# A change to a kernel

A Trainium2 kernel in raw Bass. Each change is traced through the code before it is run; then its result is given, and at the end why.

## The inputs

From the reference program:

~~~python
kernel_name = 'mk_perceiver_d2_seqx_r4_64f019'
~~~

The reference program's inputs, by name, type and shape:

~~~text
x: float32 [16, 64, 256]
ctx_1024: float32 [16, 256, 256]
mask_BxS2_ik0: int32 [16, 256]
L0_xattn_ln_l_w: float32 [256]
L0_xattn_ln_l_b: float32 [256]
L0_xattn_ln_c_w: float32 [256]
L0_xattn_ln_c_b: float32 [256]
L0_xattn_Wq: float32 [256, 1024]
L0_xattn_Wkv: float32 [256, 2048]
L0_xattn_Wo: float32 [1024, 256]
L0_xattn_bo: float32 [256]
L0_attn_wq: float32 [256, 64]
L0_attn_bq: float32 [64]
L0_attn_wqc: float32 [64, 128]
L0_attn_bqc: float32 [128]
L0_attn_wqr: float32 [256, 128]
L0_attn_bqr: float32 [128]
L0_attn_wkv: float32 [256, 64]
L0_attn_bkv: float32 [64]
L0_attn_wkr: float32 [256, 128]
L0_attn_bkr: float32 [128]
L0_attn_wkc: float32 [64, 128]
L0_attn_bkc: float32 [128]
L0_attn_wv: float32 [64, 256]
L0_attn_bv: float32 [256]
L0_attn_wo: float32 [256, 256]
L0_attn_bo: float32 [256]
L0_ffn_ln1_g: float32 [256]
L0_ffn_ln1_b: float32 [256]
L0_ffn_ln2_g: float32 [256]
L0_ffn_ln2_b: float32 [256]
L0_ffn_Wq: float32 [256, 256]
L0_ffn_Wk: float32 [256, 256]
L0_ffn_Wv: float32 [256, 256]
L0_ffn_Wo: float32 [256, 256]
L0_ffn_Wg: float32 [256, 8]
L0_ffn_W1: float32 [8, 256, 1024]
L0_ffn_b1: float32 [8, 1024]
L0_ffn_W2: float32 [8, 1024, 256]
L0_ffn_b2: float32 [8, 256]
L1_xattn_Wq: float32 [256, 256]
L1_xattn_bq: float32 [256]
L1_xattn_Wk: float32 [256, 256]
L1_xattn_bk: float32 [256]
L1_xattn_Wv: float32 [256, 256]
L1_xattn_bv: float32 [256]
L1_xattn_Wo: float32 [256, 256]
L1_xattn_bo: float32 [256]
L1_attn_W_Q: float32 [256, 256]
L1_attn_W_K: float32 [256, 256]
L1_attn_W_V: float32 [256, 256]
L1_attn_W_O: float32 [256, 256]
L1_ffn_k0: bool [512, 1024]
L1_ffn_k1: bool [1024, 1024]
L1_ffn_k2: bool [1024, 256]
L1_ffn_s0: float32 []
L1_ffn_s1: float32 []
L1_ffn_s2: float32 []
~~~

## The kernel

This version passes the check below. Parts that the changes do not touch are left out, as marked.

~~~python
from contextlib import ExitStack
import numpy as np
import concourse.bass as bass
from concourse import mybir
F32 = mybir.dt.float32
F32R = mybir.dt.float32r
BF16 = mybir.dt.bfloat16
U8 = mybir.dt.uint8
U32 = mybir.dt.uint32
I32 = mybir.dt.int32
ALU = mybir.AluOpType
ACT = mybir.ActivationFunctionType
AX_X = mybir.AxisListType.X
P = 128
B, N, D, S = 16, 64, 256, 256
T = B * N // P
KD = D // P
H = 16
INNER = 1024
VW = 66
XVW = 18
E, F = 8, 1024
FT = F // P
BT = 256
# ... lines 25 to 36 left out
def build(nc, a, out):
    with ExitStack() as ctx:
        at = [(nc.sbuf_base + 31) // 32 * 32]
        def sb(name, shape, dt=F32):
            size = int(np.prod(shape[1:])) * (1 if dt == U8 else 2 if dt == BF16 else 4)
            here = at[0]
            at[0] += (size + 31) // 32 * 32
            assert at[0] <= nc.sbuf_usable_end, (name, at[0])
            return nc.alloc_sbuf_tensor_at(name, shape, dt, offset=here)
        def sem(name):
            return ctx.enter_context(nc.semaphore(name))
        ps = ctx.enter_context(nc.psum_tensor("ps", [P, 8, 512], F32))
# ... lines 49 to 52 left out
        ident = cst[:, C_IDENT:C_IDENT + P]
# ... lines 54 to 87 left out
        def vec(name, i=0):
            at0, _ = COLS[name]
            return col[:, at0 + i:at0 + i + 1]
# ... lines 91 to 117 left out
        before = sb("before", [P, P], BF16)
# ... lines 119 to 150 left out
        class SB:
            hT = sb("sa_hT", [P, KD, P])
# ... lines 153 to 161 left out
            rinv = sb("sa_rinv", [P, H])
# ... lines 163 to 168 left out
        ffs = sb("ffs", [P, 2])
# ... lines 170 to 177 left out
        xT_hi = [sb(f"moe_xT_hi{i}", [P, KD, BT], F32R) for i in range(2)]
# ... lines 179 to 191 left out
        xT = sb("moe_xT", [P, KD, BT])
# ... lines 193 to 198 left out
        ffw0 = sb("ffw0", [P, KD, F], F32R)
        ffw1 = sb("ffw1", [P, FT, F], F32R)
# ... lines 201 to 215 left out
            rinv = sb("x1rinv", [P, H])
            att = sb("x1att", [P, D])
            attT = sb("x1attT", [P, KD, P])
            pT = sb("x1pT", [P, 2, 2, 4, 2, P])
        at[0] = mark2
# ... lines 221 to 228 stand in the diff
        ld = {k: sem("ld_" + k) for k in ("x", "rest", "const", "x0q", "x0k", "x0v", "x0o", "mla", "sq0", "sq1", "xw", "pad", "wg", "b2", "zero")}
        ld_ctx = [[sem(f"ld_ctx{l}{i}") for i in range(2)] for l in range(2)]
        ld_e = [sem(f"ld_e{i}") for i in range(2)]
        ld_ff = sem("ld_ff")
        ld_xg = [sem(f"ld_xg{i}") for i in range(2)]
# ... lines 234 to 242 left out
        rn_stats, rn_aggr, rn_eps, rn_twice, rn_rstd, rn_done = (sem(k) for k in ("rn_stats", "rn_aggr", "rn_eps", "rn_twice", "rn_rstd", "rn_done"))
        stored = sem("stored")
        block = ctx.enter_context(nc.Block())
        def ln_first(dve, srcs):
            dve.sem_inc(dve_go, 1)
            for i, src in enumerate(srcs):
                nc.vector.bn_stats(ln_st[:, i, :], src)
        def ln_statistics(dve, srcs, idx, done=0):
            dve.sem_inc(dve_go, 1)
# ... lines 252 to 255 left out
            dve.sem_inc(dve_go, 1)
# ... lines 257 to 269 left out
        ROW_BASE = {k: i * T for i, k in enumerate(("mla", "ffn", "moe", "x1", "attn", "mlp"))}
# ... lines 271 to 276 left out
        SPANS = ((0, 2 * T), (2 * T, 3 * T))
# ... lines 278 to 292 left out
        for _n in range(-2, 2 * T + 2):
# ... lines 294 to 296 left out
        def row_statistics(dve, src, s, idx):
            dve.wait_ge(rn_rstd, idx + 1)
            dve.sem_inc(dve_go, 1)
            nc.vector.bn_stats(rn_st[:, s, :], src).then_inc(rn_stats, 1)
            dve.wait_ge(rn_stats, idx + 1)
            dve.sem_inc(dve_go, 1)
            nc.vector.bn_aggr(rn_cur[:, s, :], rn_st[:, s, :]).then_inc(rn_aggr, 1)
        def row_rstd(pool, t, s, phase, idx):
# ... lines 305 to 309 left out
            if phase != "ffn":
                pool.sem_inc(pool_go, 1)
# ... lines 312 to 320 left out
            nc.gpsimd.tensor_tensor(rn_rs2[:, one], rs2, rs, ALU.mult).then_inc(rn_rstd, 1)
        def row_apply(dve, t, src, dsts, phase):
            idx, one = ROWS[phase, t], bass.ds(t, 1)
            dve.wait_ge(rn_rstd, idx + 3)
            for dst, rs in zip(dsts, (rn_rs, rn_rs2)):
                last = nc.vector.tensor_scalar(dst, src, rn_mean[:, one], rs[:, one], ALU.subtract, ALU.mult)
            last.then_inc(rn_done, 1)
        class Ring:
            def __init__(self, banks, fills, by_dve, fill, by_act_sem, by_dve_sem, more_by_dve=()):
# ... lines 330 to 336 left out
            def bank(self, t, k):
                return self.banks[self.at[t, k] % len(self.banks)]
            def wait_emptied(self, eng, t, k):
                eng.wait_ge(*self.emptied[self.at[t, k]])
            def wait_filled(self, eng, t, k):
                eng.wait_ge(self.fill, self.at[t, k] + 1)
            def wait_free(self, pe, t, k):
                n = self.at[t, k] - len(self.banks)
                if n >= 0:
                    pe.wait_ge(*self.emptied[n])
        class SA:
            fill = sem("sa_fill")
            by_act = sem("sa_by_act")
            by_dve = sem("sa_by_dve")
# ... lines 351 to 362 left out
            rinv = sem("sa_rinv")
            x_bias = sem("sa_x_bias")
            x_done = sem("sa_x_done")
        class C0:
            fill, by_act, by_dve = SA.fill, SA.by_act, SA.by_dve
# ... lines 368 to 373 left out
            scores = sem("c0_scores")
            exp = sem("c0_exp")
            clip = sem("c0_clip")
            pv = sem("c0_pv")
# ... lines 378 to 381 left out
        FILLS = [(("x0", 0), k) for k in ("cT0", "cT1", "lat", "q0", "q1") + tuple(f"K{i}" for i in range(4)) + tuple(f"A{g}{par}" for g in range(4) for par in range(2))]
        for t in range(T):
# ... lines 384 to 387 left out
            if nxt:
                FILLS += [(("x0", t + 1), k) for k in ("q0", "q1")] + [(("x0", t), "T0")]
                FILLS += [(("x0", t + 1), f"A{g}{par}") for g in range(3) for par in range(2)] + [(("x0", t + 1), "v0"), (("x0", t), "T1")]
                FILLS += [(("x0", t + 1), f"A3{par}") for par in range(2)] + [(("x0", t), "y")]
            else:
                FILLS += [(0, "hT"), (("x0", t), "T0"), (0, "lat"), (0, "rope"), (0, "qkc"), (0, "v"), (("x0", t), "T1"), (1, "hT"), (("x0", t), "y")]
        X1_FILLS = [(("x1", 0), k) for k in ("cT0", "cT1", "k0", "k1", "v0", "v1", "lat", "q")]
        for t in range(T - 1):
            X1_FILLS += [(("x1", t - 1), "pv")] * (t > 0) + [(("x1", t + 1), "cT0"), (("x1", t + 1), "cT1"), (("x1", t), "neg0")]
# ... lines 397 to 399 left out
        _lo = 2 * T
        X1_FILLS += [(("x1", T - 2), "pv"), (_lo, "hT"), (("x1", T - 1), "neg0"), (("x1", T - 2), "T"), (_lo, "k"), (_lo, "q"), (("x1", T - 1), "neg1"),
                     (_lo, "v"), (_lo + 1, "hT"), (("x1", T - 2), "y"), (_lo + 1, "k"), (_lo + 1, "q"), (("x1", T - 1), "pv"), (("x1", T - 1), "T"),
                     (_lo + 1, "v"), (("x1", T - 1), "y"), (_lo + 2, "hT")]
        for _lo, _hi in SPANS:
            if _lo:
                FILLS += X1_FILLS
            for _n in range(_lo - (0 if _lo else 1), _hi + (1 if _lo else 4)):
                def _at(m, *kinds):
# ... lines 409 to 423 stand in the diff
            RS.wait_emptied(eng, ("x0", t), k)
        def wait_filled(eng, t, k):
            RS.wait_filled(eng, ("x0", t), k)
        def wait_bank(pe, t, k):
            RS.wait_free(pe, ("x0", t), k)
        S_BANK, PV_BANK = (4, 5), 6
        def pe_x0(pe):
            g = X0
            def fill_cT(t, i):
# ... lines 433 to 435 left out
                dst = bank_of(t, f"cT{i}")
                for tok in range(4):
                    last = nc.tensor.transpose(dst[:, tok * P:tok * P + P], g.cn[:, tok, i * P:i * P + P], ident)
                last.then_inc(C0.fill, 1)
            def fill_lat(t):
                wait_bank(pe, t, "lat")
                dst = bank_of(t, "lat")
                for i in range(KD):
                    last = nc.tensor.transpose(dst[:, i * P:i * P + P], g.lat[:, i * P:i * P + P], ident)
                last.then_inc(C0.fill, 1)
            def fill_q(t, i):
# ... lines 447 to 451 left out
                dst = bank_of(t, f"q{i}")
# ... lines 453 to 457 left out
                last.then_inc(C0.fill, 1)
            def fill_K(i):
# ... lines 460 to 462 left out
                dst = bank_of(0, f"K{i}")
# ... lines 464 to 467 left out
                last.then_inc(C0.fill, 1)
            def fill_A(t, gr):
# ... lines 470 to 479 left out
                for j in range(4):
                    for par in range(2):
# ... lines 482 to 484 left out
                        if j == 3:
                            last.then_inc(C0.fill, 1)
            def fill_v(t, i):
                tok, half = i // 2, i % 2
                if i == 0:
                    pe.wait_ge(C0.cT_lo, t + 1)
                    if t == 0:
                        pe.wait_ge(C0.w_lo, KD)
                wait_bank(pe, t, f"v{i}")
                dst = bank_of(t, f"v{i}")
                hi, lo = g.cT_hi[t % 2], g.cT_lo[t % 2]
                for k in range(KD):
                    for n, (m, w) in enumerate(((hi, g.wv_hi), (hi, g.wv_lo), (lo, g.wv_hi))):
                        last = nc.tensor.matmul(dst, m[:, k, tok * P:tok * P + P], w[:, k, half * 512:half * 512 + 512],
                                                start=(k == 0 and n == 0), stop=(k == KD - 1 and n == 2))
                last.then_inc(C0.fill, 1)
            def scores(t, u):
                pg, b, kt = u // 4, u // 2 % 2, u % 2
                if u % 4 == 0:
                    for gr in (2 * pg, 2 * pg + 1):
                        wait_emptied(pe, t, f"A{gr}1")
                if 8 * t + u > 1:
                    pe.wait_ge(C0.exp, 8 * t + u - 1)
                hi, lo = g.cT_hi[t % 2], g.cT_lo[t % 2]
                keys = slice((2 * b + kt) * P, (2 * b + kt) * P + P)
                for k in range(KD):
                    for n, (w, m) in enumerate(((hi, g.A_hi), (hi, g.A_lo), (lo, g.A_hi))):
                        last = nc.tensor.matmul(ps[:, S_BANK[u % 2], :], w[:, k, keys], m[:, k, b, pg, :, :, :].rearrange("p a j n -> p (a j n)"),
                                                start=(k == 0 and n == 0), stop=(k == KD - 1 and n == 2))
                last.then_inc(C0.scores, 1)
# ... lines 515 to 531 left out
            def fill_T(t, pg):
                pe.wait_ge(C0.att, 2 * t + pg + 1)
                wait_bank(pe, t, f"T{pg}")
                dst = bank_of(t, f"T{pg}")
                for j in range(4):
                    last = nc.tensor.transpose(dst[:, j * P:j * P + P], g.att[:, 4 * pg + j, :], ident)
                last.then_inc(C0.fill, 1)
            def fill_y(t):
                if t == 0:
                    pe.wait_ge(ld["x0o"], 16)
                wait_emptied(pe, t, "T0")
                wait_emptied(pe, t, "T1")
                wait_bank(pe, t, "y")
                for k in range(8):
                    last = nc.tensor.matmul(bank_of(t, "y")[:, 0:D], g.attT[:, k, :], g.wo[:, k, :], start=(k == 0), stop=(k == 7))
                last.then_inc(C0.fill, 1)
# ... lines 548 to 662 left out
        def dve_x0(dve):
            g = X0
            def norm(t, part):
# ... lines 666 to 705 left out
            def attend(t, pg):
                n = 2 * t + pg
                dve.wait_ge(C0.pv, n + 1)
                pv = ps[:, PV_BANK:PV_BANK + 2, 0:4 * VW].rearrange("p a (j d) -> p a j d", j=4)
# ... lines 710 to 790 left out
        class C1:
            fill, by_act, by_dve = SA.fill, SA.by_act, SA.by_dve
# ... lines 793 to 806 left out
            def bank(t, k):
                return RS.bank(("x1", t), k)
            def wait_emptied(eng, t, k):
                RS.wait_emptied(eng, ("x1", t), k)
            def wait_filled(eng, t, k):
                RS.wait_filled(eng, ("x1", t), k)
            def wait_free(pe, t, k):
                RS.wait_free(pe, ("x1", t), k)
        Q1 = ps[:, 4:8, :]
        def pe_x1(pe):
# ... lines 817 to 850 left out
            def fill_v(t, i):
                R1.wait_free(pe, t, f"v{i}")
                for j in range(2):
                    tok = 2 * i + j
                    for k in range(KD):
                        for n, (m, w) in enumerate(((g.cT_hi, g.w_hi), (g.cT_hi, g.w_lo), (g.cT_lo, g.w_hi))):
                            last = nc.tensor.matmul(R1.bank(t, f"v{i}")[:, j * D:j * D + D], m[:, k, tok * P:tok * P + P], w[:, k, 1, :],
                                                    start=(k == 0 and n == 0), stop=(k == KD - 1 and n == 2))
                last.then_inc(C1.fill, 1)
# ... lines 860 to 866 left out
            def scores(t, b):
# ... lines 868 to 887 left out
            def exponents(t, b):
# ... lines 889 to 902 left out
            def fill_pv(t):
# ... lines 904 to 913 left out
                            last = nc.tensor.matmul(R1.bank(t, "pv")[64 * b:64 * b + 64, hd * XVW:hd * XVW + XVW],
                                                    g.pT[:, b, kt, r, hf, par * N:par * N + N], g.v[t % 2][:, 2 * b + kt, hd, :],
                                                    start=(kt == 0), stop=(kt == 1), skip_group_check=True)
                last.then_inc(C1.fill, 1)
            def fill_T(t):
                R1.wait_emptied(pe, t, "pv")
                R1.wait_free(pe, t, "T")
                for i in range(KD):
                    last = nc.tensor.transpose(R1.bank(t, "T")[:, i * P:i * P + P], g.att[:, i * P:i * P + P], ident)
                last.then_inc(C1.fill, 1)
            def fill_y(t):
                R1.wait_emptied(pe, t, "T")
                R1.wait_free(pe, t, "y")
                for k in range(KD):
                    last = nc.tensor.matmul(R1.bank(t, "y")[:, 0:D], g.attT[:, k, :], xw[:, k, 3, :], start=(k == 0), stop=(k == KD - 1))
                last.then_inc(C1.fill, 1)
# ... lines 930 to 1012 left out
        def dve_x1(dve):
# ... lines 1014 to 1017 left out
            def norm(t):
                if t > 0:
                    R1.wait_filled(dve, t - 1, "lat")
                row_apply(dve, t, x[:, t, :], [h[:, :]], "x1")
# ... lines 1022 to 1046 left out
            def attend(t):
# ... lines 1048 to 1050 left out
                pv = R1.bank(t, "pv")[:, 0:H * XVW].rearrange("p (h d) -> p h d", h=H)
# ... lines 1052 to 1107 left out
        def pe_self(pe, span, last):
            lo, hi = SPANS[span]
# ... lines 1110 to 1116 left out
                    last = nc.tensor.transpose(RS.bank(n, "hT")[:, k * P:k * P + P], h[:, k * P:k * P + P], ident)
# ... lines 1118 to 1137 left out
            def fill_qk(n, what):
                if what == "k":
                    RS.wait_emptied(pe, n, "hT")
                RS.wait_free(pe, n, what)
                for i in range(KD):
                    for k in range(KD):
                        last = nc.tensor.matmul(RS.bank(n, what)[:, i * P:i * P + P], square(n)[:, k, "qk".index(what), i * P:i * P + P], g.hT[:, k, :],
                                                start=(k == 0), stop=(k == 1))
                last.then_inc(SA.fill, 1)
            def fill_v(n):
                RS.wait_free(pe, n, "v")
                if ITEMS[n][0] == "mla":
                    last = nc.tensor.matmul(RS.bank(n, "v")[:, 0:D], g.cqkvT[:, :], w_mlac[:, 2 * P:2 * P + D], start=True, stop=True)
                else:
                    for k in range(KD):
                        last = nc.tensor.matmul(RS.bank(n, "v")[:, 0:D], g.hT[:, k, :], square(n)[:, k, 2, :], start=(k == 0), stop=(k == 1))
                last.then_inc(SA.fill, 1)
            def scores(n):
# ... lines 1156 to 1186 left out
            def exponents(n):
# ... lines 1188 to 1207 left out
            def fill_pv(n, hf):
# ... lines 1209 to 1217 left out
                        last = nc.tensor.matmul(RS.bank(n, "pv")[rows_b, hd * XVW:hd * XVW + XVW], g.pT[rows_b, r, at_p:at_p + N], g.v[n % 3][rows_b, hd, :],
                                                start=True, stop=True, skip_group_check=True)
                if hf == 1:
                    last.then_inc(SA.fill, 1)
            def fill_T(n):
                RS.wait_emptied(pe, n, "pv")
                RS.wait_free(pe, n, "T")
                for k in range(KD):
                    last = nc.tensor.transpose(RS.bank(n, "T")[:, k * P:k * P + P], g.att[:, k * P:k * P + P], ident)
                last.then_inc(SA.fill, 1)
            def fill_y(n):
                RS.wait_emptied(pe, n, "T")
                RS.wait_free(pe, n, "y")
                for k in range(KD):
                    w = w_mlao[:, k, :] if ITEMS[n][0] == "mla" else square(n)[:, k, 3, :]
                    last = nc.tensor.matmul(RS.bank(n, "y")[:, 0:D], g.attT[:, k, :], w, start=(k == 0), stop=(k == 1))
                last.then_inc(SA.fill, 1)
            def fill_mT(n):
                pe.wait_ge(rn_done, ROW_APPLIED["moe", n])
# ... lines 1237 to 1239 left out
                last.then_inc(SA.fill, 1)
            def fill_router(n):
# ... lines 1242 to 1245 left out
                last.then_inc(SA.fill, 1)
            def fill_rank(n):
# ... lines 1248 to 1250 left out
                dst = RS.bank(n, "rank")
# ... lines 1252 to 1254 left out
                nc.tensor.matmul(dst[:, E:2 * E], ones[:, :], picked_to[:, t, :], start=True, stop=True, skip_group_check=True).then_inc(SA.fill, 1)
            pe.wait_ge(SA.ready, span + 1)
# ... lines 1257 to 1273 left out
            else:
# ... lines 1275 to 1283 left out
                fill_qk(lo, "k")
                fill_qk(lo, "q")
                x1_neg(t, 1)
                x1_exponents(t, 0)
                fill_v(lo)
# ... lines 1289 to 1291 left out
                fill_qk(lo + 1, "k")
                fill_qk(lo + 1, "q")
                x1_pv(t)
                scores(lo)
                x1_T(t)
                fill_v(lo + 1)
                x1_y(t)
                fill_hT(lo + 2)
            for n in range(lo - (1, 0)[span], hi + (4, 1)[span]):
# ... lines 1301 to 1306 stand in the diff
                        scores(n + 1)
                    fill_rope(n + 2)
                    if back:
                        fill_pv(n - 1, 0)
                    fill_qkc(n + 2)
                    if back:
                        fill_pv(n - 1, 1)
                else:
                    if ahead:
                        scores(n + 1)
                    if front:
                        fill_qk(n + 2, "k")
                    if back:
                        fill_pv(n - 1, 0)
                    if front:
                        fill_qk(n + 2, "q")
                    if back:
                        fill_pv(n - 1, 1)
                if routed(span, n - 3):
# ... lines 1326 to 1340 left out
        def act_self(act, span, last):
            lo, hi = SPANS[span]
            g = SB
            def hT(n):
                RS.wait_filled(act, n, "hT")
# ... lines 1346 to 1351 left out
                last.then_inc(SA.by_act, 1)
            def lat(n):
                RS.wait_filled(act, n, "lat")
                nc.scalar.activation(g.cqkvT[:, :], RS.bank(n, "lat")[:, 0:P], ACT.Gelu, bias=vec("bqkv")).then_inc(SA.by_act, 1)
            def qkc(n):
# ... lines 1357 to 1361 left out
                nc.scalar.activation(g.kT[n % 3][:, 0, :], bank[:, P:2 * P], ACT.Gelu, bias=vec("bkc")).then_inc(SA.by_act, 1)
# ... lines 1363 to 1367 left out
            def q(n):
                RS.wait_filled(act, n, "q")
                for par in range(2):
                    last = nc.scalar.activation(g.qbd[n % 3][:, :, :, par, :], RS.bank(n, "q")[:, 0:D].rearrange("p (k b n) -> p k b n", k=2, b=2), ACT.Copy,
                                                scale=par_of[:, par:par + 1])
                last.then_inc(SA.by_act, 1)
            def v(n):
                RS.wait_filled(act, n, "v")
                nc.scalar.activation(g.v[n % 3][:, :, 0:16], RS.bank(n, "v")[:, 0:D].rearrange("p (h d) -> p h d", h=H), ACT.Copy).then_inc(SA.by_act, 1)
            def neg(n):
                RS.wait_filled(act, n, "neg")
                nc.scalar.activation(g.negT[:, :], RS.bank(n, "neg")[:, 0:N].bitcast(BF16), ACT.Copy).then_inc(SA.by_act, 1)
            def exps(n):
                act.wait_ge(SA.e_ps, n + 1)
                nc.scalar.activation(g.pT[:, :, :], QS[:, :, 0:D], ACT.Exp, scale=0.25).then_inc(SA.exp, 1)
            def attT(n):
# ... lines 1384 to 1390 left out
                last.then_inc(SA.by_act, 1)
            def mT(n):
# ... lines 1393 to 1395 left out
                last.then_inc(SA.by_act, 1)
# ... lines 1397 to 1404 left out
            else:
# ... lines 1406 to 1408 left out
                hT(lo)
# ... lines 1410 to 1415 left out
                hT(lo + 1)
                x1_exps(t, 1)
                q(lo + 1)
                x1_attT(t)
                v(lo + 1)
                hT(lo + 2)
            for n in range(lo - (1, 0)[span], hi + (2, 1)[span]):
# ... lines 1423 to 1428 stand in the diff
                    rope(n + 2)
                    nc.scalar.activation(exp_next[:, :], eps[:, 0:1], ACT.Exp)
                elif front:
                    q(n + 2)
                    v(n + 2)
                if back:
                    attT(n - 1)
                if here:
                    exps(n)
                if n + 3 < hi:
                    hT(n + 3)
                if routed(span, n - 2):
# ... lines 1441 to 1450 stand in the diff
            def norm(n):
                stage, t = ITEMS[n]
                if n > lo:
                    RS.wait_filled(dve, n - 1, "hT")
                row_apply(dve, t, x[:, t, :], [u[:, t, :], h[:, :]] if stage == "ffn" else [h[:, :]], stage)
            def rotate(n):
                RS.wait_filled(dve, n, "rope")
                cos, sin = cst[:, C_COS:C_COS + P], cst[:, C_SIN:C_SIN + P]
                for i, (bias, tab) in enumerate((("bqr", cos), ("bqs", sin), ("bkr", cos), ("bks", sin))):
                    last = nc.vector.scalar_tensor_tensor(g.rope[:, i, :], RS.bank(n, "rope")[:, i * P:i * P + P], vec(bias), tab, ALU.add, ALU.mult)
                last.then_inc(SA.by_dve, 1)
# ... lines 1462 to 1464 left out
            def v(n):
                RS.wait_filled(dve, n, "v")
                nc.vector.tensor_copy(g.v[n % 3][:, :, 0:16], RS.bank(n, "v")[:, 0:D].rearrange("p (h d) -> p h d", h=H)).then_inc(SA.by_dve, 1)
            def k(n):
                RS.wait_filled(dve, n, "k")
                nc.vector.tensor_copy(g.kT[n % 3][:, :, :], RS.bank(n, "k")[:, 0:D].rearrange("p (k n) -> p k n", k=KD)).then_inc(SA.by_dve, 1)
            def maximum(n):
# ... lines 1472 to 1476 left out
                nc.vector.tensor_scalar(g.neg[:, :, 0:4], g.max[:, :, :], -1.0, None, ALU.mult).then_inc(SA.neg_hi, 1)
                dve.wait_ge(SA.neg_hi, n + 1)
                nc.vector.scalar_tensor_tensor(g.neg[:, :, 4:8], g.max[:, :, :], -1.0, g.neg[:, :, 0:4], ALU.mult, ALU.subtract).then_inc(SA.neg, 1)
            def attend(n):
                RS.wait_filled(dve, n, "pv")
                if n > lo:
                    RS.wait_filled(dve, n - 1, "T")
                pv = RS.bank(n, "pv")[:, 0:H * XVW].rearrange("p (h d) -> p h d", h=H)
                nc.vector.reciprocal(g.rinv[:, :], pv[:, :, 16]).then_inc(SA.rinv, 1)
                dve.wait_ge(SA.rinv, n + 1)
                nc.vector.tensor_tensor(g.att[:, :].rearrange("p (h d) -> p h d", h=H), pv[:, :, 0:16],
                                        g.rinv[:, :].rearrange("p (h o) -> p h o", o=1).broadcast_to((P, H, 16)), ALU.mult).then_inc(SA.by_dve, 1)
            def residual(n):
                stage, t = ITEMS[n]
                dst = u[:, t, :] if stage == "ffn" else x[:, t, :]
# ... lines 1492 to 1494 left out
                nc.vector.tensor_tensor(dst, RS.bank(n, "y")[:, 0:D], dst, ALU.add).then_inc(SA.by_dve, 1)
                RS.wait_emptied(dve, n, "y")
                idx = ROWS[NEXT[stage], t]
                row_statistics(dve, dst, idx % 2, idx)
            def moe_norm(n):
                t = ITEMS[n][1]
                dve.wait_ge(SA.x_done, t + 1)
                row_apply(dve, t, u[:, t, :], [u[:, t, :]], "moe")
# ... lines 1503 to 1505 left out
            if span == 1:
                R1.wait_filled(dve, T - 1, "lat")
            norm(lo)
            dve.wait_ge(SA.ready, span + 1)
            if span == 0:
                x0_attend, x0_attT, x0_residual = last
                rotate(lo)
                x0_attend(T - 1, 1)
                v(lo)
                norm(lo + 1)
# ... lines 1516 to 1521 stand in the diff
                x1_attend(t - 1)
                x1_maximum(t, 1)
                norm(lo + 1)
                k(lo)
                x1_residual(t - 1)
                k(lo + 1)
                x1_attend(t)
                maximum(lo)
                norm(lo + 2)
# ... lines 1531 to 1544 stand in the diff
                    v(n + 2)
                if n + 3 < hi:
                    norm(n + 3)
                if routed(span, n - 2):
                    moe_norm(n - 2)
                if back:
                    residual(n - 1)
                if routed(span, n - 3):
# ... lines 1553 to 1560 stand in the diff
                t = ITEMS[n][1]
                pool.wait_ge(rn_done, ROW_APPLIED[n])
                nc.gpsimd.tensor_tensor(x[:, t, :], x[:, t, :], rows[:, 1, :], ALU.add).then_inc(SA.x_bias, 1)
            def add_u(n):
                t = ITEMS[n][1]
                RS.wait_emptied(pool, n, "y")
                pool.sem_inc(pool_go, 1)
                nc.gpsimd.tensor_tensor(x[:, t, :], x[:, t, :], u[:, t, :], ALU.add).then_inc(SA.x_done, 1)
            def scatter(n):
# ... lines 1570 to 1573 left out
                pool.wait_ge(rn_done, ROW_APPLIED["moe", n])
                for i in range(2):
                    nc.gpsimd.indirect_dma_start(moe_in, bass.IndirectOffsetOnAxis(slot[:, 2 * t + i:2 * t + i + 1], 0), u[:, t, :], None).then_inc(MO.spread, 16)
            if span == 0:
# ... lines 1578 to 1594 left out
        class MO:
# ... lines 1596 to 1611 left out
            xT_ps = sem("mo_xT_ps")
            xT = sem("mo_xT")
            xT_hi = sem("mo_xT_hi")
# ... lines 1615 to 1617 left out
            hi = sem("mo_hi")
            split = sem("mo_split")
# ... lines 1620 to 1636 left out
        def route_start(dve):
# ... lines 1638 to 1641 left out
            nc.vector.tensor_scalar(block_off[:, :], iota, float(BT), None, ALU.mult).then_inc(MO.route, 1)
            nc.vector.tensor_scalar(end_slot[:, :], iota, float(BT), float(BT), ALU.mult, ALU.add).then_inc(MO.route, 1)
# ... lines 1644 to 1715 left out
        def expert_part(b, i):
            s = b % 2
            hi, lo, w, sl = ((ew1_hi, ew1_lo, ew1, slice(i, i + 1)), (ew2_hi, ew2_lo, ew2, slice(4 * i - 8, 4 * i - 4)))[i // 2]
            return hi[s][:, sl, :], lo[s][:, sl, :], w[s][:, sl, :]
        def expert_upper(act, b, i):
            hi, lo, w = expert_part(b, i)
# ... lines 1722 to 1725 left out
        def expert_lower(dve, b, i):
            hi, lo, w = expert_part(b, i)
            dve.wait_ge(MO.w_hi, 4 * b + i + 1)
            nc.vector.tensor_tensor(lo, w, hi.bitcast(F32), ALU.subtract).then_inc(MO.w_lo_dve, 1)
        def expert_lower_pool(pool, b, i):
            hi, lo, w = expert_part(b, i)
            pool.wait_ge(MO.w_hi, 4 * b + i + 1)
            nc.gpsimd.tensor_tensor(lo, w, hi.bitcast(F32), ALU.subtract).then_inc(MO.w_lo_pool, 1)
        def pe_moe(pe):
# ... lines 1735 to 1751 left out
            def rows_T(b):
                pe.wait_ge(ld_xg[b % 2], 16 * (b // 2) + 16)
                if b > 0:
                    pe.wait_ge(MO.xT, b)
                for c in range(2):
                    for k in range(KD):
                        last = nc.tensor.transpose(ps[:, XT_BANK, k * BT + c * P:k * BT + c * P + P], xg[b % 2][:, c, k * P:k * P + P], ident)
                last.then_inc(MO.xT_ps, 1)
# ... lines 1760 to 1802 left out
        def act_moe(act):
# ... lines 1804 to 1808 left out
            def rows_T(b):
                act.wait_ge(MO.xT_ps, b + 1)
                if b > 0:
                    act.wait_ge(MO.xT_lo, b)
                for k in range(KD):
                    last = nc.scalar.activation(xT[:, k, :], ps[:, XT_BANK, k * BT:k * BT + BT], ACT.Identity,
                                                bias=vec("ln2_b", k), scale=vec("ln2_g", k))
                last.then_inc(MO.xT, 1)
# ... lines 1817 to 1854 left out
        def dve_moe(dve):
# ... lines 1856 to 1892 left out
            def rows_T(b):
                dve.wait_ge(MO.xT, b + 1)
                if b > 1:
                    dve.wait_ge(MO.h_ps, NP * (b - 1))
                nc.vector.tensor_copy(xT_hi[b % 2][:, :, :], xT[:, :, :]).then_inc(MO.xT_hi, 1)
                dve.wait_ge(MO.xT_hi, b + 1)
                nc.vector.tensor_tensor(xT_lo[b % 2][:, :, :], xT[:, :, :], xT_hi[b % 2][:, :, :].bitcast(F32), ALU.subtract).then_inc(MO.xT_lo, 1)
            def hidden(n):
# ... lines 1901 to 1903 left out
                nc.vector.tensor_copy(eh_hi[n % 3][:, :], eh[n % 3][:, :]).then_inc(MO.hi, 1)
                dve.wait_ge(MO.hi, n + 1)
                nc.vector.tensor_tensor(eh_lo[n % 3][:, :], eh[n % 3][:, :], eh_hi[n % 3][:, :].bitcast(F32), ALU.subtract).then_inc(MO.split, 1)
# ... lines 1907 to 1909 left out
            for n in range(NP * NB):
# ... lines 1911 to 1921 left out
                if n in (NP, 3 * NP):
# ... lines 1923 to 1927 left out
                    nc.vector.tensor_scalar(padneg[:, 8 * i:8 * i + 8, :], maskrow[:, :, :], 0.0, NEG, ALU.is_equal, ALU.mult).then_inc(MO.pad, 1)
# ... lines 1929 to 1935 left out
        def moe_combine(dve, t, idx):
# ... lines 1937 to 1939 left out
            nc.vector.scalar_tensor_tensor(x[:, t, :], yg[t % 4][:, 0, :], gw[:, t, 0:1], x[:, t, :], ALU.mult, ALU.add).then_inc(MO.added, 1)
            dve.wait_ge(MO.added, 2 * t + 1)
            nc.vector.scalar_tensor_tensor(x[:, t, :], yg[t % 4][:, 1, :], gw[:, t, 1:2], x[:, t, :], ALU.mult, ALU.add).then_inc(MO.added, 1)
# ... lines 1943 to 1959 left out
        class FF:
            w0 = sem("ff_w0")
            w = sem("ff_w")
            scale = sem("ff_scale")
            xT_ps = sem("ff_xT_ps")
            xT_hi = sem("ff_xT_hi")
            xT = sem("ff_xT")
            r_ps = sem("ff_r_ps")
            r_free = sem("ff_r_free")
            h_free = sem("ff_h_free")
            hi = sem("ff_hi")
            hi_odd = sem("ff_hi_odd")
            split = sem("ff_split")
            y_ps = sem("ff_y_ps")
            y_free = sem("ff_y_free")
        def dve_ff_weights(dve, i):
            dve.wait_ge(ld_ff, 48)
            nc.vector.tensor_tensor(ffw0[:, i, :], raw0[:, i, :], raw0[:, KD + i, :], ALU.subtract).then_inc(FF.w0, 1)
        def act_ff_weights(act, t):
            act.wait_ge(ld_ff, 48)
# ... lines 1980 to 2012 stand in the diff
                        if i == 0:
                            pe.wait_ge(FF.split, 16 * c + 8 + k + 1)
                        for part in range(2):
                            last = nc.tensor.matmul(ps[:, 6 + i % 2, 0:D], f1[part][:, k, i * P:i * P + P], ffw2[:, k, :],
# ... lines 2017 to 2084 stand in the diff
                    nc.vector.scalar_tensor_tensor(x[:, t, :], ps[:, 6 + i % 2, 0:D], vec("s2"), x[:, t, :], ALU.mult, ALU.add).then_inc(FF.y_free, 1)
        @block.sync
        def _(sp):
            def whole(dst, src, s):
                sp.dma_start(dst, src).then_inc(s, 16)
            def weight(name):
# ... lines 2091 to 2139 left out
            def rows_of(b):
                if b > 1:
                    sp.wait_ge(MO.xT_ps, b - 1)
# ... lines 2143 to 2289 left out
~~~

## The check

Each version is built for the chip and then run in the instruction-level simulator with its race detector on. The run must end, and the outputs must be finite and agree with the reference within bounds. A version can fail by a data race, a semaphore race, a deadlock, NaN or inf, wrong values, a read of memory that it has not written, or a refusal by the build. The simulator fills memory that was never written with NaN and refuses most reads of bytes that still belong to an earlier tile. The race detector takes semaphore waits and drains, with what follows from them, as order. Queue order serves between TensorE's matmuls and transposes, except in the row-tile case below; on another engine it does not order a compute instruction's write after an earlier compute instruction's read, whatever the distance. It also counts as data races, when nothing orders them, two engines on one PSUM bank and 32-partition quadrant, reads included; two matmuls from different row tiles of one tiling mode into one bank and quadrant; and two Pool instructions in which different Q7 cores both read or both write the same 16 partitions, the cores being counted from each operand's start partition. A wait on an engine's compute instruction covers its earlier compute instructions. Most reads of SBUF or PSUM bytes last written under another tensor's name are refused, padding included.

## Change 1, to the kernel above

~~~diff
--- before.py
+++ after.py
@@ -221,8 +221,8 @@
         fxT = [sb(f"fxT{i}", [P, KD, 512], F32R) for i in range(2)]
         fn = [h, sb("fn1", [P, D])]
         fh = [sb(f"fh{i}", [P, 512]) for i in range(2)]
+        f0 = [sb(f"f0_{i}", [P, FT, 512], F32R) for i in range(2)]
         raw_at = at[0]
-        f0 = [sb(f"f0_{i}", [P, FT, 512], F32R) for i in range(2)]
         f1 = [sb("f1_0", [P, FT, 512], F32R), nc.alloc_sbuf_tensor_at("f1_1", [P, FT, 512], F32R, offset=h1_at)]
         raw0, raw1, raw2 = (nc.alloc_sbuf_tensor_at(f"ffraw{i}", [P, k, n], U8, offset=raw_at + o)
                             for i, (k, n, o) in enumerate(((2 * KD, F, 0), (FT, F, 2 * KD * F), (FT, D, (2 * KD + FT) * F))))
@@ -409,15 +409,26 @@
                     return [(m, k) for k in kinds if _lo <= m < _hi]
                 def _routed(m, k):
                     return [(m, k)] if routed(_lo, m) else []
+                def _ff(kind, *which):
+                    return [(("ff", t), kind) for t in which] if _lo else []
                 FILLS += _at(_n, "neg")
+                if _lo and _n >= _hi - 3:
+                    if _n == _hi - 3:
+                        FILLS += _at(_n + 2, "k") + _ff("T", 0, 1) + _at(_n + 2, "q") + _at(_n - 1, "pv") + _at(_n + 2, "v") + _at(_n - 1, "T", "y") + _ff("T", 2, 3)
+                    else:
+                        f = 3 * (_n - _hi + 2)
+                        FILLS += _ff("h", f, f + 1) + _at(_n - 1, "pv") + _ff("h", *range(f + 2, min(f + 3, FT))) + _at(_n - 1, "T", "y")
+                    continue
                 FILLS += _at(_n + 2, *(("lat", "rope", "qkc") if is_mla(_n + 2) else ("k", "q"))) + _at(_n - 1, "pv")
                 FILLS += _routed(_n - 3, "router") + _at(_n + 2, "v") + _at(_n - 1, "T", "y")
                 FILLS += _at(_n + 3, "hT") + _routed(_n - 2, "mT") + _routed(_n - 3, "rank")
         _more = [(n, "v") for n, (k, _) in enumerate(ITEMS) if k == "mla"] + [(n, k) for n, k in FILLS if k[0] == "A"]
+        _more += [(("ff", t), "T") for t in range(4)]
         _more += [(("x1", t), k) for t in range(T) for k in ("cT0", "q", "k1")]
         RS = Ring([ps[:, i, :] for i in range(4)], FILLS, ("cT1", "q1", "K1", "K3", "v1", "v3", "v5", "v7", "T1", "rope", "k", "pv", "y", "router", "rank"),
                   SA.fill, SA.by_act, SA.by_dve, _more)
         QS = ps[:, 4:8, :]
+        last_fill = [max(n for n in range(len(FILLS)) if n % 4 == i) for i in range(4)]
         def bank_of(t, k):
             return RS.bank(("x0", t), k)
         def wait_emptied(eng, t, k):
@@ -1301,6 +1312,33 @@
                 here, ahead, front, back = lo <= n < hi, lo <= n + 1 < hi, n + 2 < hi, lo <= n - 1 < hi
                 if here:
                     fill_neg(n)
+                if span == 1 and n >= hi - 3:
+                    f = 3 * (n - hi + 2)
+                    if ahead:
+                        scores(n + 1)
+                    if n == hi - 3:
+                        fill_qk(n + 2, "k")
+                        ff_rows(pe, 0)
+                        ff_rows(pe, 1)
+                        fill_pv(n - 1, 0)
+                        fill_qk(n + 2, "q")
+                        fill_pv(n - 1, 1)
+                        fill_v(n + 2)
+                    else:
+                        ff_hidden(pe, f)
+                        fill_pv(n - 1, 0)
+                        ff_hidden(pe, f + 1)
+                        fill_pv(n - 1, 1)
+                        if f + 2 < FT:
+                            ff_hidden(pe, f + 2)
+                    fill_T(n - 1)
+                    if here:
+                        exponents(n)
+                    fill_y(n - 1)
+                    if n == hi - 3:
+                        ff_rows(pe, 2)
+                        ff_rows(pe, 3)
+                    continue
                 if is_mla(n + 2):
                     fill_lat(n + 2)
                     if ahead:
@@ -1423,6 +1461,13 @@
                 here, front, back = lo <= n < hi, n + 2 < hi, lo <= n - 1 < hi
                 if here:
                     neg(n)
+                if span == 1 and n == hi - 3:
+                    ff_upper(act, 0)
+                    ff_upper(act, 1)
+                if span == 1 and n > hi - 3:
+                    f = 3 * (n - hi + 2)
+                    for i in range(f, min(f + 3, FT)):
+                        ff_relu(act, i)
                 if is_mla(n + 2):
                     lat(n + 2)
                     qkc(n + 2)
@@ -1441,10 +1486,12 @@
                     mT(n - 2)
                 if span == 0 and 2 <= n < 10:
                     expert_upper(act, (n - 2) // 4, (n - 2) % 4)
-                if span == 1 and n > lo + 1:
-                    act_ff_weights(act, n - 2 - lo)
-                if n == hi and span == 1:
-                    act_ff_weights(act, FT - 1)
+                if span == 1 and n == hi - 3:
+                    ff_upper(act, 2)
+                    ff_upper(act, 3)
+                if span == 1 and lo + 2 <= n < lo + 6:
+                    for i in range(2):
+                        act_ff_weights(act, 2 * (n - lo - 2) + i)
         def dve_self(dve, span, last):
             lo, hi = SPANS[span]
             g = SB
@@ -1516,6 +1563,7 @@
                 x0_attT(T - 1)
                 x0_residual(T - 1)
             else:
+                dve_ff_start(dve)
                 x1_maximum, x1_attend, x1_residual = last
                 t = T - 1
                 x1_maximum(t, 0)
@@ -1531,14 +1579,29 @@
                 x1_residual(t)
             for n in range(lo - (1, 0)[span], hi + (4, 1)[span]):
                 ahead, front, back = lo <= n + 1 < hi, n + 2 < hi, lo <= n - 1 < hi
+                if span == 1 and n == hi - 3:
+                    ff_norm(dve, 0)
+                    ff_norm(dve, 1)
                 if ahead:
                     maximum(n + 1)
+                if span == 1 and n > hi - 3:
+                    ff_split(dve, 3 * (n - hi + 2))
                 if is_mla(n + 2):
                     rotate(n + 2)
                 elif front:
                     k(n + 2)
+                if span == 1 and n == hi - 3:
+                    ff_lower(dve, 0)
+                    ff_lower(dve, 1)
                 if back:
                     attend(n - 1)
+                if span == 1 and n == hi - 3:
+                    ff_norm(dve, 2)
+                    ff_norm(dve, 3)
+                if span == 1 and n > hi - 3:
+                    f = 3 * (n - hi + 2)
+                    for i in range(f + 1, min(f + 3, FT)):
+                        ff_split(dve, i)
                 if routed(span, n - 4) or routed(span, n - 3):
                     route_slot_top(dve, n - 4 if routed(span, n - 4) else None, n - 3 if routed(span, n - 3) else None)
                 if is_mla(n + 2):
@@ -1553,8 +1616,11 @@
                     route_rank(dve, n - 3)
                 if span == 0 and n in (3, 5, 7, 9):
                     expert_lower(dve, (n - 3) // 4, (n - 3) % 4)
-                if span == 1 and n in (lo + 4, lo + 6):
-                    dve_ff_weights(dve, (n - lo - 4) // 2)
+                if span == 1 and n == hi - 3:
+                    ff_lower(dve, 2)
+                    ff_lower(dve, 3)
+                if span == 1 and n in (lo + 2, lo + 3):
+                    dve_ff_weights(dve, n - lo - 2)
         def pool_self(pool, span):
             lo, hi = SPANS[span]
             def add_bias(n):
@@ -1980,33 +2046,102 @@
             one = bass.ds(t, 1)
             nc.scalar.activation(ffw1[:, one, :], raw1[:, one, :], ACT.Identity, bias=minus1[:, :], scale=2.0).then_inc(FF.w, 1)
             nc.scalar.activation(ffw2[:, one, :], raw2[:, one, :], ACT.Identity, bias=minus1[:, :], scale=2.0).then_inc(FF.w, 1)
+        def dve_ff_start(dve):
+            nc.vector.tensor_scalar(ffs[:, 0:1], vec("s0"), 4.0, None, ALU.mult).then_inc(FF.scale, 1)
+            nc.vector.tensor_scalar(ffs[:, 1:2], vec("s1"), 2.0, None, ALU.mult).then_inc(FF.scale, 1)
+            for k, v in ((FF.h_free, 2), (FF.y_free, 2)):
+                dve.sem_inc(k, v)
+        def ff_bank(t):
+            return RS.bank(("ff", t), "T") if t < 4 else ps[:, t % 2, :]
+        def ff_rows(pe, t):
+            pe.wait_ge(rn_done, ROW_BASE["mlp"] + t + 1)
+            if t < 4:
+                RS.wait_free(pe, ("ff", t), "T")
+            elif t < 6:
+                RS.wait_emptied(pe, *FILLS[last_fill[t % 2]])
+            else:
+                pe.wait_ge(FF.xT, t - 5)
+            for k in range(KD):
+                last = nc.tensor.transpose(ff_bank(t)[:, k * P:k * P + P], fn[t % 2][:, k * P:k * P + P], ident)
+            last.then_inc(SA.fill if t < 4 else FF.xT_ps, 1)
+        def ff_norm(dve, t):
+            if t == 0:
+                RS.wait_filled(dve, 3 * T - 1, "hT")
+            elif 1 < t < 6:
+                RS.wait_filled(dve, ("ff", t - 2), "T")
+            elif t > 5:
+                dve.wait_ge(FF.xT_ps, t - 5)
+            row_apply(dve, t, x[:, t, :], [fn[t % 2][:, :]], "mlp")
+        def ff_upper(act, t):
+            i = t % 4
+            if t < 4:
+                RS.wait_filled(act, ("ff", t), "T")
+            else:
+                act.wait_ge(FF.xT_ps, t - 3)
+            nc.scalar.activation(fxT[0][:, :, i * P:i * P + P], ff_bank(t)[:, 0:D].rearrange("p (k n) -> p k n", k=2), ACT.Copy).then_inc(FF.xT_hi, 1)
+        def ff_lower(dve, t):
+            i = t % 4
+            dve.wait_ge(FF.xT_hi, t + 1)
+            nc.vector.tensor_tensor(fxT[1][:, :, i * P:i * P + P], ff_bank(t)[:, 0:D].rearrange("p (k n) -> p k n", k=2),
+                                    fxT[0][:, :, i * P:i * P + P].bitcast(F32), ALU.subtract).then_inc(SA.by_dve if t < 4 else FF.xT, 1)
+        def ff_hidden(pe, f):
+            if f == 0:
+                pe.wait_ge(FF.w0, KD)
+                for t in range(4):
+                    RS.wait_emptied(pe, ("ff", t), "T")
+            RS.wait_free(pe, ("ff", f), "h")
+            for k in range(KD):
+                for part in range(2):
+                    last = nc.tensor.matmul(RS.bank(("ff", f), "h"), ffw0[:, k, f * P:f * P + P], fxT[part][:, k, :],
+                                            start=(k == 0 and part == 0), stop=(k == KD - 1 and part == 1))
+            last.then_inc(SA.fill, 1)
+        def ff_relu(act, f):
+            if f == 0:
+                act.wait_ge(FF.scale, 2)
+            RS.wait_filled(act, ("ff", f), "h")
+            act.wait_ge(FF.h_free, f + 1)
+            nc.scalar.activation(fh[f % 2][:, :], RS.bank(("ff", f), "h"), ACT.Relu, scale=ffs[:, 0:1]).then_inc(SA.by_act, 1)
+            if f % 2 == 1:
+                RS.wait_emptied(act, ("ff", f), "h")
+                nc.scalar.activation(f0[0][:, f, :], fh[1][:, :], ACT.Copy).then_inc(FF.hi_odd, 1)
+        def ff_split(dve, f):
+            if f % 2 == 0:
+                RS.wait_emptied(dve, ("ff", f), "h")
+                nc.vector.tensor_copy(f0[0][:, f, :], fh[0][:, :]).then_inc(FF.hi, 1)
+            ff_split_lower(dve, f, f0, f)
+        def ff_split_lower(dve, n, dst, f):
+            if f % 2 == 0:
+                dve.wait_ge(FF.hi, n // 2 + 1)
+            else:
+                dve.wait_ge(FF.hi_odd, n // 2 + 1)
+            nc.vector.tensor_tensor(dst[1][:, f, :], fh[f % 2][:, :], dst[0][:, f, :].bitcast(F32), ALU.subtract).then_inc(FF.split, 1)
+            dve.wait_ge(FF.split, n + 1)
+            dve.sem_inc(FF.h_free, 1)
+        FF_LAYERS = ((0, 1), (1, 0), (1, 1))
         def pe_ff(pe):
-            def rows_T(t):
-                pe.wait_ge(rn_done, ROW_BASE["mlp"] + t + 1)
-                pe.wait_ge(FF.xT, t + 1)
-                for k in range(KD):
-                    last = nc.tensor.transpose(ps[:, t % 2, k * P:k * P + P], fn[t % 2][:, k * P:k * P + P], ident)
-                last.then_inc(FF.xT_ps, 1)
-            pe.wait_ge(FF.w0, KD)
             pe.wait_ge(FF.w, 2 * FT)
-            for t in range(4):
-                rows_T(t)
-            for c in range(2):
-                pe.wait_ge(FF.xT, 4 * c + 6)
-                for layer, (w, src, ks) in enumerate(((ffw0, fxT, KD), (ffw1, f0, FT))):
-                    for f in range(FT):
-                        n = 16 * c + 8 * layer + f
-                        if c == 0 and layer == 1 and f in (0, 4):
-                            rows_T(4 + f // 2)
-                            rows_T(5 + f // 2)
-                        pe.wait_ge(FF.r_free, n + 1)
-                        for k in range(ks):
-                            if layer == 1 and f == 0:
-                                pe.wait_ge(FF.split, 16 * c + k + 1)
-                            for part in range(2):
-                                last = nc.tensor.matmul(ps[:, 2 + f % 4, :], w[:, k, f * P:f * P + P], src[part][:, k, :],
-                                                        start=(k == 0 and part == 0), stop=(k == ks - 1 and part == 1))
-                        last.then_inc(FF.r_ps, 1)
+            for c, layer in FF_LAYERS:
+                if c == 1 and layer == 0:
+                    pe.wait_ge(FF.xT, 4)
+                w, src, ks = ((ffw0, fxT, KD), (ffw1, f0, FT))[layer]
+                for f in range(FT):
+                    n = 16 * c + 8 * layer + f
+                    if c == 0 and f in (0, 4):
+                        ff_rows(pe, 4 + f // 2)
+                        ff_rows(pe, 5 + f // 2)
+                    if n < FT + 2:
+                        RS.wait_emptied(pe, *FILLS[last_fill[2 + f]])
+                    elif n > FT + 3:
+                        pe.wait_ge(FF.r_free, n - FT - 3)
+                    for k in range(ks):
+                        if layer == 1 and f == 0:
+                            pe.wait_ge(FF.split, 16 * c + k + 1)
+                        for part in range(2):
+                            last = nc.tensor.matmul(ps[:, 2 + f % 4, :], w[:, k, f * P:f * P + P], src[part][:, k, :],
+                                                    start=(k == 0 and part == 0), stop=(k == ks - 1 and part == 1))
+                    last.then_inc(FF.r_ps, 1)
+                if layer == 0:
+                    continue
                 for i in range(4):
                     pe.wait_ge(FF.y_free, 4 * c + i + 1)
                     for k in range(FT):
@@ -2017,68 +2152,37 @@
                                                     start=(k == 0 and part == 0), stop=(k == FT - 1 and part == 1))
                     last.then_inc(FF.y_ps, 1)
         def act_ff(act):
-            def upper(t):
-                i = t % 4
-                act.wait_ge(FF.xT_ps, t + 1)
-                nc.scalar.activation(fxT[0][:, :, i * P:i * P + P], ps[:, t % 2, 0:D].rearrange("p (k n) -> p k n", k=2), ACT.Copy).then_inc(FF.xT_hi, 1)
-            act.sem_inc(FF.r_free, 4)
-            act.wait_ge(FF.scale, 2)
-            for t in range(4):
-                upper(t)
-            for c in range(2):
-                for layer, dst in enumerate((f0, f1)):
-                    for f in range(FT):
-                        n = 16 * c + 8 * layer + f
-                        if c == 0 and layer == 1 and f in (0, 4):
-                            upper(4 + f // 2)
-                            upper(5 + f // 2)
-                        act.wait_ge(FF.r_ps, n + 1)
-                        act.wait_ge(FF.h_free, n + 1)
-                        nc.scalar.activation(fh[f % 2][:, :], ps[:, 2 + f % 4, :], ACT.Relu, scale=ffs[:, layer:layer + 1]).then_inc(FF.r_free, 1)
-                        if f % 2 == 1:
-                            act.wait_ge(FF.r_free, n + 5)
-                            nc.scalar.activation(dst[0][:, f, :], fh[1][:, :], ACT.Copy).then_inc(FF.hi_odd, 1)
+            for c, layer in FF_LAYERS:
+                dst = (f0, f1)[layer]
+                for f in range(FT):
+                    n = 16 * c + 8 * layer + f
+                    if c == 0 and f in (0, 4):
+                        ff_upper(act, 4 + f // 2)
+                        ff_upper(act, 5 + f // 2)
+                    act.wait_ge(FF.r_ps, n - FT + 1)
+                    act.wait_ge(FF.h_free, n + 1)
+                    nc.scalar.activation(fh[f % 2][:, :], ps[:, 2 + f % 4, :], ACT.Relu, scale=ffs[:, layer:layer + 1]).then_inc(FF.r_free, 1)
+                    if f % 2 == 1:
+                        act.wait_ge(FF.r_free, n - FT + 1)
+                        nc.scalar.activation(dst[0][:, f, :], fh[1][:, :], ACT.Copy).then_inc(FF.hi_odd, 1)
         def dve_ff(dve):
-            nc.vector.tensor_scalar(ffs[:, 0:1], vec("s0"), 4.0, None, ALU.mult).then_inc(FF.scale, 1)
-            nc.vector.tensor_scalar(ffs[:, 1:2], vec("s1"), 2.0, None, ALU.mult).then_inc(FF.scale, 1)
-            for k, v in ((FF.xT, 2), (FF.h_free, 2), (FF.y_free, 2)):
-                dve.sem_inc(k, v)
-            def norm(t):
-                if t > 1:
-                    dve.wait_ge(FF.xT_ps, t - 1)
-                row_apply(dve, t, x[:, t, :], [fn[t % 2][:, :]], "mlp")
-            def lower(t):
-                i = t % 4
-                dve.wait_ge(FF.xT_hi, t + 1)
-                nc.vector.tensor_tensor(fxT[1][:, :, i * P:i * P + P], ps[:, t % 2, 0:D].rearrange("p (k n) -> p k n", k=2),
-                                        fxT[0][:, :, i * P:i * P + P].bitcast(F32), ALU.subtract).then_inc(FF.xT, 1)
-            RS.wait_emptied(dve, 3 * T - 1, "y")
-            norm(0)
-            norm(1)
-            for t in range(4):
-                lower(t)
-                if t < 2:
-                    norm(t + 2)
-            for c in range(2):
-                for layer, dst in enumerate((f0, f1)):
-                    for f in range(FT):
-                        n = 16 * c + 8 * layer + f
-                        dve.wait_ge(FF.r_free, n + 5)
-                        if f % 2 == 0:
-                            nc.vector.tensor_copy(dst[0][:, f, :], fh[0][:, :]).then_inc(FF.hi, 1)
-                            dve.wait_ge(FF.hi, n // 2 + 1)
-                        else:
-                            dve.wait_ge(FF.hi_odd, n // 2 + 1)
-                        nc.vector.tensor_tensor(dst[1][:, f, :], fh[f % 2][:, :], dst[0][:, f, :].bitcast(F32), ALU.subtract).then_inc(FF.split, 1)
-                        dve.wait_ge(FF.split, n + 1)
-                        dve.sem_inc(FF.h_free, 1)
-                        if c == 0 and layer == 0 and f in (4, 5):
-                            norm(f)
-                        if c == 0 and layer == 1 and f in (0, 1):
-                            lower(4 + f)
-                            norm(6 + f)
-                        if c == 0 and layer == 1 and f in (4, 5):
-                            lower(2 + f)
+            ff_norm(dve, 4)
+            ff_norm(dve, 5)
+            for c, layer in FF_LAYERS:
+                dst = (f0, f1)[layer]
+                for f in range(FT):
+                    n = 16 * c + 8 * layer + f
+                    if f % 2 == 0:
+                        dve.wait_ge(FF.r_free, n - FT + 1)
+                        nc.vector.tensor_copy(dst[0][:, f, :], fh[0][:, :]).then_inc(FF.hi, 1)
+                    ff_split_lower(dve, n, dst, f)
+                    if c == 0 and f in (0, 1):
+                        ff_lower(dve, 4 + f)
+                        ff_norm(dve, 6 + f)
+                    if c == 0 and f in (4, 5):
+                        ff_lower(dve, 2 + f)
+                if layer == 0:
+                    continue
                 for i in range(4):
                     t = 4 * c + i
                     dve.wait_ge(FF.y_ps, t + 1)
~~~

### Trace

1. Hunks in order.
- Allocation: `f0` (2 x 16384 bytes) goes before `raw_at`, so `raw0..2` lie under `f1_0` instead of `f0`.
- FILLS: adds `("ff", t)` "T" and `("ff", f)` "h" for `_n` 21..24, `_more` for T, and `last_fill`.
- `pe_self`, `act_self`, `dve_self`: take FF row transposes and layer 0 of chunk 0 in trips 21..24. Weight conversion is earlier.
- `dve_ff_start` carries the scales and initial increments.
- `ff_*` helpers are new. `pe_ff`, `act_ff`, `dve_ff` walk `FF_LAYERS` with recounted `r_ps`, `r_free`, `xT`.

2. Allocation. The old order was f0_0, f0_1, f1_0; the new order is the same, so the total and every f address stand. Raw is 4096 + 8192 + 2048 = 14336 bytes, within the 16384 of `f1_0`, but starts 32768 bytes higher. Does an `f1` write meet a live raw? ACT waits `FF.r_ps`, and PE first waits `FF.w` >= 16, raised by all 16 conversions. `FF.w0` is also met before the first hidden fill. Closed. The load's guard against older tenants at the moved address lies in omitted lines; undecided.

3. Does the PE order match FILLS? Trip 21 lists neg21, k23, T0, T1, q23, pv20, v23, T20, y20, T2, T3. PE issues these with scores(22) and exponents(21) between, and pv increments only at half 1, after q. Trip 22, f = 0: h0, h1, pv21, h2, T21, y21. Trip 23, f = 3: h3, h4, pv22, h5, T, y. Trip 24, f = 6: h6, h7, pv23, T, y; `range(8, 8)` is empty and `f + 2 < FT` false. All agree; hT(23) was the last of trip 20.

4. Does each emptier follow the same order? DVE trip 21: k23, ff_lower 0 and 1, attend 20, residual 20, ff_lower 2 and 3; the list gives k23, T0, T1, pv20, y20, T2, T3. ACT trip 21: neg21, q23, v23, attT 20, as listed. ACT trip 22: neg22, relu 0..2, attT 21, against neg22, h0, h1, h2, T21. Trips 23 and 24 repeat it. `by_act` and `by_dve` thresholds stay true.

5. Can the ring lock? With T0 = 0: T1 1, q 2, pv 3, v 4, T 5, y 6, T2 7, T3 8, neg22 9, h0 10, h1 11, pv21 12, h2 13, T21 14, y21 15, neg23 16, h3 17, h4 18. T0 needs y19, emptied in trip 20. v23 needs T0: ff_lower(0) after ff_upper(0), ahead of attend(20). T2 needs pv20. h0 needs y20, h1 needs T2, pv21 needs T3, h2 needs neg22. T21 needs h0: relu(0) needs `h_free` 1, initially 2. h3 needs h2: relu(2) needs 3, from ff_split(0), which precedes attend(21). h7 (24) needs h5 (20): relu(5) needs 6, from split(3), the first DVE work of trip 23 when `ahead` is false. y23 (27) needs h6 (23): relu(6) needs 7, from split(4) in trip 23. No cycle.

6. Are rows 0..3 ready at trip 21? residual(19) gives t = 3 in trip 20, and its `wait_emptied` orders x. `ROW_BASE["mlp"]` is 40; all 40 earlier applies are issued by trip 20, so ff_rows(t) needs 41 + t, as ff_norm raises it. Pool's loop is partly omitted; its rstd for row 3 hangs on `rn_aggr` as far as printed. `fn[0]` is `h`: ff_norm(0) waits for hT of 23, its last reader. ff_norm(2) and (3) wait for fills T0 and T1.

7. Do two engines meet in a ring bank? ACT copies in ff_upper, DVE waits `xT_hi` t + 1, and PE reuses only after `by_dve`. The h banks have ACT alone. Under the Trainium skill's PSUM page the guard must be by bank and quadrant; these waits are.

8. `fh`: relu(f) needs split(f - 2), which raises `h_free` after a wait on `FF.split`. For odd f, DVE waits `hi_odd`, covering ACT's read of `fh[1]`. `fxT`: ff_hidden(0) waits all four T emptied, which follow `xT_hi`. ff_upper(4) overwrites block 0 after `xT_ps` 1, issued by PE behind h7, so every read is covered.

9. Handover to `pe_ff`. Rows 4 and 5 use banks 0 and 1 and wait `last_fill[0]` and `[1]`; n = 8, 9 wait `last_fill[2]` and `[3]`. Is n = 10, in bank 4, unguarded? No wait is printed for n = 10, 11. Bank 4's last readers are maximum(23) and exps(23); pv23 needed exps(23), and T23 was emptied by ACT later. PE waited on these. Banks 6 and 7 follow alike. n = 12 waits `r_free` 1, the relu of n = 8: same bank 2.

10. Counts. n = 8: `r_ps` 1, `h_free` 9 = 2 + 7, with 10 available after eight splits; `hi` 5, `split` 9. n = 9: `hi_odd` 5 after four. n = 31: `r_ps` 24, the 24th fill. `FF.xT` starts at 0 now: ff_rows(6) needs 1 from ff_lower(4), (7) needs 2, and c = 1 needs 4 from rows 4..7. ff_norm(6) needs `xT_ps` 1, ff_upper(7) needs 4. Each of these semaphores keeps one raiser.

11. Order in `FF_LAYERS`. (0,1) reads f0 after splits 1..8; four y tiles read f1 after 9..16; (1,0) rewrites f0 behind `r_ps` of n = 16, later than PE's reads. (1,1) rewrites f1 behind the y matmuls. DVE runs rows 4..7 at f = 0, 1, 4, 5, matching PE at f = 0 and 4; ff_rows(6) waits on DVE work at f = 0, already possible. No lock.

12. Weights. `dve_ff_weights` 0, 1 at 18, 19 gives `w0` = 2 before trip 22. `act_ff_weights` covers 0..7 in trips 18..21, `w` = 16. ACT already waited for `ld_ff` at trip 18 in the passing order. `ffs` is written before `FF.scale` 2.

13. Forecast: printed counts, orders and banks close. The riskiest new access is ff_upper(4) over `fxT`, closed by `act.wait_ge(FF.xT_ps, t - 3)`. What remains is the moved raw staging, whose load guard is not printed; a data race there is the leading alternative.

Verdict before the run: it passes the check (chance of passing: 77 in 100).

### Result

The version passed the check. It also gave the right result on a Trainium2 chip.

## Why change 1 passed

A near version failed with a data race:

~~~text
PsumBankConflict: PSUM bank conflict (core 0): DVE READ(ps) and the earlier PE WRITE(ps) both use PSUM bank 2, partitions 0-31, and nothing orders them: the earlier instruction is PE instruction #7256 and engine DVE is only synchronized with PE instructions through #7243.
Prior Instruction I-14780 :  PE Matmult out=[dt.float32@ps_set+1276:[[4096, 64], [1, 18]]] in=[dt.float32@sa_v2_152_set+252:[[288, 64], [1, 18]], dt.float32@sa_pT_156_set+896:[[1024, 64], [1, 64]]] start_tensor_calc=True stop_tensor_calc=True tile_size=(64, 64) tile_position=(0, 0) 
[cut]
~~~

From that version to this one:

~~~diff
--- before.py
+++ after.py
@@ -415,8 +415,8 @@
                 if _lo and _n >= _hi - 3:
                     if _n == _hi - 3:
-                        FILLS += _at(_n + 2, "k") + _ff("T", 0, 1) + _at(_n - 1, "pv") + _at(_n + 2, "q", "v") + _at(_n - 1, "T", "y") + _ff("T", 2, 3)
+                        FILLS += _at(_n + 2, "k") + _ff("T", 0, 1) + _at(_n + 2, "q") + _at(_n - 1, "pv") + _at(_n + 2, "v") + _at(_n - 1, "T", "y") + _ff("T", 2, 3)
                     else:
                         f = 3 * (_n - _hi + 2)
-                        FILLS += _ff("h", f) + _at(_n - 1, "pv") + _ff("h", *range(f + 1, min(f + 3, FT))) + _at(_n - 1, "T", "y")
+                        FILLS += _ff("h", f, f + 1) + _at(_n - 1, "pv") + _ff("h", *range(f + 2, min(f + 3, FT))) + _at(_n - 1, "T", "y")
                     continue
                 FILLS += _at(_n + 2, *(("lat", "rope", "qkc") if is_mla(_n + 2) else ("k", "q"))) + _at(_n - 1, "pv")
~~~

The fragile place is the new fill order. `wait_filled` waits for `self.at[t, k] + 1`, a position in FILLS, while all fills raise one count, `SA.fill`. The list must therefore follow the order of PE's increments.

PE splits pv: `fill_pv(n - 1, 0)`, then `fill_qk(n + 2, "q")` or `ff_hidden(pe, f + 1)`, then `fill_pv(n - 1, 1)`. Only the second half raises the count. This version lists q, or `_ff("h", f, f + 1)`, ahead of pv, which matches.

The near version listed pv before q and before h(f + 1), with no printed difference in the PE code. The increment of q or h(f + 1) then met the wait in `attend`, so DVE could read the pv bank while half 1 was still being written.

The message shows this: the unordered PE write takes `sa_v2` and `sa_pT`, so it is a pv matmul, #7256, and DVE is covered only through #7243. `sa_v2` fits n = 20 or n = 23 among the changed trips, and bank 2 in the message is the ring bank of pv at n = 20. #7243 is likely the last matmul of q.

The deciding rule, position equals increment order, comes from the code. The bank and quadrant conflict comes from the message and the PSUM page.

The trace in hindsight. Step 3 decided it: "pv increments only at half 1, after q", with all four trips compared against the list. Step 4 adds the matching order of the emptying engines. A recount of the ring positions, the `h_free`, `r_ps` and `xT` values and the raw bytes agrees with the trace. Step 13 ranked `ff_upper(4)` as riskiest, while the near run points to the order closed in step 3. Steps 2 and 13 left the raw load guard to unprinted lines, step 6 left Pool's loop, and step 9 left the score bank waits. The passing run settles these for the checker, and the chip gave the right result in the run made.

To carry over. When a ring derives wait values from a position in a fill list, place each fill where its increment is issued, not where its first matmul is. Recheck this wherever a change puts another fill between the halves of a split one.
